# A change to a kernel

A Trainium2 kernel in Tile. Each change is traced through the code before it is run; then its result is given, and at the end why.

## The inputs

From the reference program:

~~~python
kernel_name = 'mk_macaron_d2_jaxref_r8_5292e3'
~~~

The reference program's inputs, by name, type and shape:

~~~text
L0_attn_x: float32 [2, 512, 512]
L0_attn_norm_w: float32 [512]
L0_attn_in_proj_w: float32 [18560, 512]
L0_attn_conv_w: float32 [10240, 4]
L0_attn_conv_b: float32 [10240]
L0_attn_dt_bias: float32 [128]
L0_attn_A_log: float32 [128]
L0_attn_Dp: float32 [128]
L0_attn_gnorm_w: float32 [8192]
L0_attn_out_proj_w: float32 [512, 8192]
L0_ffn_w1: int32 [5504, 64]
L0_ffn_s1: float32 [11008]
L0_ffn_w2: int32 [5504, 64]
L0_ffn_s2: float32 [11008]
L0_ffn_w3: int32 [5504, 64]
L0_ffn_s3: float32 [11008]
L1_attn_Wq: float32 [512, 512]
L1_attn_Wk: float32 [128, 512]
L1_attn_Wv: float32 [128, 512]
L1_attn_Wo: float32 [512, 512]
L1_ffn_Wq: float32 [64, 512]
L1_ffn_Wr: float32 [48, 64]
L1_ffn_aux_keys: float32 [128, 64]
L1_ffn_aux_values: float32 [128, 512]
L1_ffn_Wvd: float32 [32, 512]
L1_ffn_Wvu: float32 [512, 32]
L1_ffn_Wu1: float32 [128, 512]
L1_ffn_bu1: float32 [128]
L1_ffn_Wu2: float32 [1, 128]
L1_ffn_bu2: float32 [1]
L1_ffn_gate_w1: float32 []
L1_ffn_gate_bias: float32 []
L1_ffn_log_rel: float32 [128]
~~~

## The kernel

This version passes the check below. Parts that the changes do not touch are left out, as marked.

~~~python
from contextlib import ExitStack, contextmanager
import numpy as np
import concourse.bacc as bacc
import concourse.bass as bass
import concourse.tile as tile
from concourse import mybir
from concourse.bass_utils import run_bass_kernel_spmd as run_spmd
F32 = mybir.dt.float32
BF16 = mybir.dt.bfloat16
F32R = mybir.dt.float32r
I32 = mybir.dt.int32
AF = mybir.ActivationFunctionType
ALU = mybir.AluOpType
AX = mybir.AxisListType
P = 128
NB, S, D = 2, 512, 512
NT = NB * S // P
NC = S // P
KD = D // P
# ... lines 20 to 24 left out
    tiles = [(k[4 * i : 4 * i + 4], [(n, 0, P)]) for n, k in enumerate(kinds) for i in range(2)]
# ... lines 26 to 33 left out
NH, HP, NG = 128, 64, 8
# ... lines 35 to 40 left out
class Step:
    def __init__(self, g, b, q):
        self.g, self.b, self.q = g, b, q
        self.ct = g * PAIRS + q
        self.h0 = 2 * self.ct
        self.n = f"{self.ct}_{b}"
    def after(self):
        g, b = divmod(NB * self.g + self.b + 1, NB)
        return (g, b) if g < NG else None
class Memory:
    def __init__(self, k, n, pool, work):
        self.k, self.nc, self.n, self.pool, self.work = k, k.nc, n, pool, work
        self.hT, self.start, self.turn = k.norm_parts(f"m{n}", self.half, lazy=True)
        self.steps = k.norm_steps
        self.mv, self.rstd = k.norm_values
# ... lines 56 to 62 stand in the diff
    def half(self, t, h):
        x = self.k.x[t]
        self.nc.vector.scalar_tensor_tensor(
            out=x, in0=h, scalar=0.5, in1=x, op0=ALU.mult, op1=ALU.add
        )
        return h
    def spread(self):
        nc, n, lv = self.nc, self.n, self.u
# ... lines 71 to 76 stand in the diff
        nc.tensor.matmul(pt, lhsT=self.k.ones, rhs=tot, start=True, stop=True)
        nc.vector.tensor_scalar(
            out=tot, in0=pt, scalar1=1.0 / (NB * S), scalar2=1e-6, op0=ALU.mult, op1=ALU.add
        )
        nc.vector.reciprocal(tot, tot)
        nc.vector.tensor_scalar(
            out=lv, in0=lv, scalar1=tot, scalar2=0.5, op0=ALU.mult, op1=ALU.mult
        )
    def learn(self, b):
        nc, n, m = self.nc, self.n, self.m
        pz = self.k.ps("dd", [P, S], f"pmz{n}_{b}")
        for k in range(KD):
            nc.tensor.matmul(
                pz, lhsT=m["m_wu1"][:, k, :], rhs=self.hT[b][:, k, :],
                start=k == 0, stop=k == KD - 1,
            )
        z, th = self.work("acc", f"mz{n}_{b}"), self.work("th", f"mt{n}_{b}")
        nc.scalar.activation(z, pz, AF.Identity, bias=m["m_cols"][:, 0:1])
        self.th[b] = z, th
    def gelu(self, b):
        nc, (z, th) = self.nc, self.th[b]
        nc.vector.tensor_tensor(out=th, in0=z, in1=z, op=ALU.mult)
        nc.vector.tensor_scalar(
            out=th, in0=th, scalar1=0.044715, scalar2=1.0, op0=ALU.mult, op1=ALU.add
        )
        nc.vector.tensor_tensor(out=th, in0=th, in1=z, op=ALU.mult)
        nc.scalar.activation(th, th, AF.Tanh, scale=float(np.sqrt(2.0 / np.pi)))
    def learned(self, b):
        nc, n, m = self.nc, self.n, self.m
        z, th = self.th.pop(b)
# ... lines 107 to 113 stand in the diff
                start=True, stop=True,
# ... lines 115 to 123 stand in the diff
                start=k == 0, stop=k == KD - 1,
            )
        q = self.q[b] = self.work("q", f"mq{n}_{b}")[:BOT]
# ... lines 127 to 133 stand in the diff
    def score(self, b, c):
        nc, n, m = self.nc, self.n, self.m
        t = b * NC + c
        cs = slice(c * P, (c + 1) * P)
        ps = self.k.ps("y", [P, 2, NSLOT], f"psc{n}_{t}")
        nc.tensor.matmul(ps[:, 0, :], lhsT=self.rq[b][:, cs], rhs=m["rk"], start=True, stop=True)
        nc.tensor.matmul(ps[:, 1, :], lhsT=self.q[b][:, cs], rhs=m["m_keys"], start=True, stop=True)
        sc, at, rest = (
            self.pool.tile([P, NSLOT], F32, tag=x, name=f"{x}{n}_{t}", bufs=1 + (x == "at"))
            for x in ("sc", "at", "rest")
        )
        for i, (dst, size) in enumerate(((sc, RDIM), (at, BOT))):
            nc.vector.scalar_tensor_tensor(
                out=dst, in0=ps[:, i, :], scalar=1.0 / float(np.sqrt(size)), in1=m["rel"],
                op0=ALU.mult, op1=ALU.add,
            )
        top = self.pool.tile([P, 8], F32, tag="top", name=f"top{n}_{t}", bufs=2)
        nc.vector.max(out=top, in_=sc)
        nc.vector.match_replace(out=rest, in_to_replace=top, in_values=sc, imm_value=-3e38)
        nc.vector.tensor_tensor(out=rest, in0=rest, in1=sc, op=ALU.is_equal)
        nc.vector.scalar_tensor_tensor(
            out=at, in0=rest, scalar=-BIG, in1=at, op0=ALU.mult, op1=ALU.add
        )
        nc.vector.tensor_reduce(out=top[:, 0:1], in_=at, axis=AX.X, op=ALU.max, negate=True)
        nc.scalar.activation(
            at, at, AF.Exp, bias=top[:, 0:1], accum_out=self.sums[:, t : t + 1]
        )
        self.at[t] = at
    def weight(self, b, c):
# ... lines 163 to 208 stand in the diff
        nc = self.nc
        self.const = ctx.enter_context(tc.tile_pool(name="const", bufs=1))
        self.xpool = ctx.enter_context(tc.tile_pool(name="xpool", bufs=1))
        self.dram = ctx.enter_context(
            tc.tile_pool(name="scratch", bufs=1, space=bass.MemoryType.DRAM)
        )
        masks = self.const.tile([P, 4, P], F32, name="masks")
        nc.sync.dma_start(out=masks, in_=a["masks"])
        self.ident = masks[:, 0, :]
        self.upper = masks[:, 1, :]
        self.below = masks[:, 2, :]
        self.ones = masks[:, 3, :]
        self.eps = self.const.tile([P, 2], F32, name="eps")
        nc.vector.memset(self.eps[:, 0:1], EPS)
        nc.vector.memset(self.eps[:, 1:2], 4.0 * EPS)
        self.npool = ctx.enter_context(tc.tile_pool(name="npool", bufs=1))
        self.x = [
            self.xpool.tile([P, D], F32, name=f"x{t}", tag=f"x{t}") for t in range(NT)
# ... lines 227 to 233 left out
    def ssm_const(self):
# ... lines 235 to 237 left out
        ):
            self.sc = pool
            self.small = pool.tile([P, 80 * 5 + 2 * NPT + KD], F32, name="small")
            self.later = pool.tile([P, S], F32, name="later")
            self.bias = pool.tile([P, 2, NH], F32, name="bias")
# ... lines 243 to 260 left out
    def ps(self, tag, shape, name):
        if tag not in self.psum:
            tag = "s"
        return self.psum[tag].tile(shape, F32, tag=tag, name=name)
# ... lines 265 to 268 left out
    def w2(self, src, name):
        t = self.w2pool.tile([P, D], F32, tag="w2", name=name)
        self.nc.sync.dma_start(out=t, in_=src)
        return t
    def norm_parts(self, tag, each=None, gain=None, lazy=False):
        nc, pool = self.nc, self.npool
        mv = pool.tile([P, NT, 2], F32, tag="mv", name=f"mv_{tag}", bufs=2)
        rstd = pool.tile([P, NT], F32, tag="rstd", name=f"rstd_{tag}", bufs=2)
        new = lambda b: self.xpool.tile([P, KD, S], F32, tag=f"hT{b}", name=f"hT{b}_{tag}")
        hT = [None if lazy else new(b) for b in range(NB)]
# ... lines 279 to 284 left out
        def root(t, to):
            nc.scalar.activation(
                rstd[:, t:to], mv[:, t:to, 1], AF.Sqrt, bias=self.eps[:, 0:1]
            )
        def centre(t):
            r = rstd[:, t : t + 1]
            h = pool.tile([P, D], F32, tag="h", name=f"h_{tag}{t}", bufs=3)
            nc.vector.tensor_scalar(
                out=h, in0=self.x[t], scalar1=mv[:, t, 0:1], scalar2=r,
                op0=ALU.subtract, op1=ALU.mult,
            )
            done[t] = h if each is None else each(t, h)
        def start(t):
# ... lines 298 to 300 left out
            nc.vector.reciprocal(r, r)
            centre(t)
        def over(t, to):
            nc.vector.reciprocal(rstd[:, t:to], rstd[:, t:to])
        self.norm_steps = stats, root, over, centre
        def turn(t, bank="tr"):
            h = done.pop(t)
            pt = self.ps(bank, [P, KD, P], f"hps_{tag}{t}")
            for k in range(KD):
                nc.tensor.transpose(pt[:, k, :], h[:, k * P : (k + 1) * P], self.ident)
            c = t % NC
            if hT[t // NC] is None:
                hT[t // NC] = new(t // NC)
            dst = hT[t // NC][:, :, c * P : (c + 1) * P]
            if gain is None:
                nc.scalar.copy(dst, pt)
            else:
                nc.vector.tensor_tensor(
                    out=dst, in0=pt, in1=gain.unsqueeze(2).to_broadcast([P, KD, P]), op=ALU.mult
# ... lines 320 to 335 left out
    def unpack_in(self, pool, which, ht):
# ... lines 337 to 340 left out
        sc = pool.tile([P, KD, P], F32, tag="sc", name=f"sc{which}_{ht}", bufs=3)
        for half in range(2):
            rows = slice(half * 64, half * 64 + 64)
            nc.sync.dma_start(out=wi[rows], in_=q)
            nc.sync.dma_start(out=sc[rows], in_=s[half].partition_broadcast(64))
# ... lines 346 to 349 left out
        nc.vector.tensor_tensor(out=wt, in0=wi, in1=sc, op=ALU.mult)
        return wt
    def unpack_out(self, pool, ht):
        nc = self.nc
        wi = pool.tile([P, D], I32, tag="wi", name=f"wi2_{ht}", bufs=3)
        sc = pool.tile([P, D], F32, tag="sc", name=f"sc2_{ht}", bufs=3)
        nc.sync.dma_start(out=wi, in_=self.a["q2"][ht])
        for qd in range(4):
            rows = slice(qd * 32, qd * 32 + 32)
            nc.sync.dma_start(
                out=sc[rows], in_=self.a["s2"][ht, qd].partition_broadcast(32)
# ... lines 361 to 367 left out
        wt = self.w2pool.tile([P, D], F32, tag="w2", name=f"w2_{ht}")
        nc.vector.tensor_tensor(out=wt, in0=wi, in1=sc, op=ALU.mult)
        return wt
    def ffn_norm(self, n):
        hT, _, turn = self.norm_parts(f"f{n}")
        return hT, self.norm_steps, turn
    def ffn(self, n, then=None, during=None):
# ... lines 375 to 379 left out
        def weight(which, ht):
            if first:
                t = (
                    self.unpack_out(pool, ht)
                    if which == 2
                    else self.unpack_in(pool, which, ht)
                )
                keep = self.dram.tile(
                    list(t.shape), F32, name=f"keep{which}_{ht}", tag=f"k{which}_{ht}"
                )
                keeps.append((keep, t))
                self.kept[which, ht] = keep
                return t
            load = self.w2 if which == 2 else self.w
            return load(self.kept[which, ht], f"wk{which}_{ht}")
# ... lines 395 to 400 left out
        def product(dst, w, x, start=True, stop=True):
            for k in range(2):
                nc.tensor.matmul(
                    dst, lhsT=w[:, k, :], rhs=x[:, k, :],
                    start=start and k == 0, stop=stop and k == 1, skip_group_check=True,
                )
        def sums(ht):
            w1, w3 = weight(1, ht), weight(3, ht)
            lo, hi = slice(0, 2), slice(2, 4)
            if ht:
# ... lines 411 to 414 left out
                tt(s[:, lo], w3[:, lo], w3[:, hi], ALU.add)
                tt(s[:, hi], s[:, lo], w1[:, lo], ALU.subtract)
                tt(u[:, hi], w1[:, lo], w3[:, lo], ALU.subtract)
                tt(u[:, lo], w1[:, hi], s[:, hi], ALU.subtract)
# ... lines 419 to 429 left out
        def gated(g, a):
            th = self.early.tile([P, S], F32, tag="th", name="th", bufs=2)
            nc.scalar.activation(th, a, AF.Tanh, scale=0.5)
            nc.vector.scalar_tensor_tensor(
                out=g, in0=th, scalar=1.0, in1=a, op0=ALU.add, op1=ALU.mult
            )
        def begin(ht):
            w1, w3, s, u = ws[ht]
            g = act[ht]
            x, r2, r7 = st[ht] = tuple(
                self.ps(tag, [P, S], f"f{tag}{n}_{ht}") for tag in ("mm", "dd", "y")
            )
            product(x, w1[:, :2], hT[0][:, :2], stop=False)
            nc.scalar.copy(g[:, 0, :], x)
            product(r2, w1[:, 2:], hT[0][:, 2:])
        def begun(ht):
            g = act[ht]
            tt(g[:, 0, :], st[ht][1], g[:, 0, :], ALU.add)
        def middle(ht):
# ... lines 449 to 451 left out
            product(x, s[:, 2:], T[1], start=False, stop=False)
            nc.scalar.copy(u2, x)
            product(r7, v[:, 2:], T[2], stop=False)
            product(x, s[:, :2], T[0], start=False, stop=False)
            nc.scalar.copy(u4, x)
            gated(act[ht][:, 0, :], act[ht][:, 0, :])
            tt(u4, r7, u4, ALU.add)
            st[ht] = x, r7, u2, u4
        def end(ht):
            w1, w3, s, u = ws.pop(ht)
            x, r7, u2, u4 = st.pop(ht)
            g = act[ht]
            product(x, u[:, :2], hT[1][:, 2:], start=False)
            product(r7, w3[:, 2:], T[3], start=False)
            gated(g[:, 1, :], x)
            tt(g[:, 1, :], g[:, 1, :], u4, ALU.mult)
            tt(u2, r7, u2, ALU.add)
            tt(g[:, 0, :], g[:, 0, :], u2, ALU.mult)
        with tc.tile_pool(name=f"ffn{n}", bufs=2) as pool, self.in_order():
            act = [
                pool.tile([P, NB, S], F32, tag=f"act{ht}", name=f"act{n}_{ht}", bufs=1)
# ... lines 473 to 478 left out
            U = [
                self.early.tile([P, 2, S], F32, tag=x, name=f"U{n}_{x}") for x in ("end", "whole")
# ... lines 481 to 496 left out
            sums(0)
            if first:
                self.load(1)
            p0 = banks(0, "mm" if first else "y", "dd" if first else "y")
            plain(0, 0, 0, *p0)
            if not first:
                plain(0, 0, 1, *p0)
                sums(1)
            for t in range(NC, NT):
# ... lines 506 to 511 left out
            over(NT - 1, NT)
            centre(NT - 1)
            if not first:
                begin(1)
            for t in range(NC + 1, NT):
# ... lines 517 to 521 left out
            p1 = banks(1, "mm", "dd")
            for i in range(2):
                plain(0, 1, i, *p1)
            tt(T[0], hT[1][:, :2], hT[0][:, :2], ALU.subtract)
            tt(T[1], hT[1][:, 2:], T[0], ALU.subtract)
            if first:
                sums(1)
            tt(T[2], hT[1][:, 2:], hT[1][:, :2], ALU.subtract)
            tt(T[3], hT[0][:, 2:], T[1], ALU.subtract)
# ... lines 531 to 533 left out
            w2.append(weight(2, 0))
            for ht in range(1, NHT):
# ... lines 536 to 538 left out
                if ht > 1:
                    end(ht - 1)
                keep()
                if ht + 1 < NHT:
                    sums(ht + 1)
                middle(ht)
                w2.append(weight(2, ht))
            keep()
            end(NHT - 1)
            parts = then() if then is not None else None
            if parts is not None:
                hT, start, turn = parts
            for t in range(NT):
                b, c = divmod(t, NC)
                po = self.ps("mm", [P, D], f"fo{n}_{t}")
                for ht in range(NHT):
                    nc.tensor.matmul(
                        po, lhsT=act[ht][:, b, c * P : (c + 1) * P], rhs=w2[ht],
                        start=ht == 0, stop=ht == NHT - 1,
                    )
                    if parts is not None:
                        during(t, ht, hT)
                if parts is not None and t > 0:
                    turn(t - 1)
                nc.vector.scalar_tensor_tensor(
                    out=self.x[t], in0=po, scalar=0.25, in1=self.x[t],
                    op0=ALU.mult, op1=ALU.add,
                )
                if parts is not None and t < NT - 1:
# ... lines 568 to 572 left out
    def ssm(self, hT, start, turn):
        tc, nc = self.tc, self.nc
        self.hT, self.start, self.turn = hT, start, turn
        with ExitStack() as ctx:
            self.sp = ctx.enter_context(tc.tile_pool(name="ssm", bufs=1))
            ctx.enter_context(self.banks("psum_s", tr=1, po=4, dd=1, mm=1, y=1))
            ctx.enter_context(self.in_order())
            self.steps = [
                Step(g, b, q) for g in range(NG) for b in range(NB) for q in range(PAIRS)
# ... lines 582 to 585 left out
    def ssm_norm(self):
# ... lines 587 to 589 left out
        nc.sync.dma_start(out=self.bias, in_=a["ssm_rows"].partition_broadcast(P))
# ... lines 591 to 596 left out
        ms = self.sc.tile([P, NT], F32, name="ms")
        def each(t, h):
            nc.gpsimd.tensor_tensor(out=self.x[t], in0=self.x[t], in1=h, op=ALU.add)
            sq = self.sc.tile([P, D], F32, tag="sqn", name=f"sqn{t}", bufs=2)
            m = ms[:, t : t + 1]
            nc.scalar.activation(sq, h, AF.Square, accum_out=m)
            nc.scalar.activation(m, m, AF.Sqrt, bias=self.eps[:, 0:1], scale=1.0 / D)
            nc.vector.reciprocal(m, m)
# ... lines 605 to 607 left out
    def dt_z(self, b):
        nc, (z, e, o) = self.nc, self.zeo
        bs = slice(b * NC, (b + 1) * NC)
# ... lines 611 to 617 left out
        nc.vector.tensor_tensor(
            out=z[:, bs, :], in0=pz, in1=self.bias[:, 0:1, :].to_broadcast([P, NC, NH]), op=ALU.add
        )
    def dt_exp(self, b):
        nc, (z, e, o) = self.nc, self.zeo
        bs = slice(b * NC, (b + 1) * NC)
        nc.scalar.activation(e[:, bs, :], z[:, bs, :], AF.Abs)
        nc.scalar.activation(e[:, bs, :], e[:, bs, :], AF.Exp, scale=-1.0)
    def dt_one(self, b):
        nc, (z, e, o) = self.nc, self.zeo
        bs = slice(b * NC, (b + 1) * NC)
        nc.vector.tensor_scalar(
            out=o[:, bs, :], in0=e[:, bs, :], scalar1=1.0, scalar2=None, op0=ALU.add
        )
    def dt_log(self, b):
        nc = self.nc
        bs = slice(b * NC, (b + 1) * NC)
        z, e, o = (v[:, bs, :] for v in self.zeo)
        nc.scalar.activation(self.dt[:, bs, :], o, AF.Ln)
        nc.vector.scalar_tensor_tensor(
            out=e, in0=o, scalar=-1.0, in1=e, op0=ALU.add, op1=ALU.subtract
        )
        nc.scalar.activation(o, self.dt[:, bs, :], AF.Exp, scale=-1.0)
    def dt_rest(self, b):
        nc = self.nc
        bs = slice(b * NC, (b + 1) * NC)
        z, e, o = (v[:, bs, :] for v in self.zeo)
        dt = self.dt[:, bs, :]
        nc.vector.tensor_tensor(out=e, in0=e, in1=o, op=ALU.mult)
        nc.vector.tensor_tensor(out=dt, in0=dt, in1=e, op=ALU.subtract)
    def a_dt(self, b):
        nc = self.nc
        bs = slice(b * NC, (b + 1) * NC)
        z, e, o = (v[:, bs, :] for v in self.zeo)
        dt = self.dt[:, bs, :]
        nc.vector.scalar_tensor_tensor(
            out=dt, in0=z, scalar=0.0, in1=dt, op0=ALU.max, op1=ALU.add
        )
        nc.vector.scalar_tensor_tensor(
            out=e, in0=dt, scalar=-1.0, in1=self.bias[:, 1:2, :].to_broadcast([P, NC, NH]),
            op0=ALU.mult, op1=ALU.mult,
        )
    def decay(self, b, name, tag):
        nc = self.nc
        bs = slice(b * NC, (b + 1) * NC)
        m = {"start": self.upper, "dt_end": self.below, "whole": self.ones}[name]
        pd = self.ps(tag, [P, NC, NH], f"pd_{name}{b}")
        nc.tensor.matmul(pd, lhsT=m, rhs=self.zeo[1][:, bs, :], start=True, stop=True)
        d = self.dec[name][:, bs, :]
        nc.scalar.activation(d, pd, AF.Exp)
        if name == "dt_end":
            nc.vector.tensor_tensor(out=d, in0=d, in1=self.dt[:, bs, :], op=ALU.mult)
    def row(self, b, i, tag):
# ... lines 671 to 673 left out
        pt = self.ps(tag, [P, NC, P], f"rt{i}_{b}")
        for c in range(NC):
            nc.tensor.transpose(pt[:, c, :], v[:, b * NC + c, :], self.ident)
        if b and i:
            to = self.early.tile([P, S], F32, tag="th", name=f"row{i}_{b}", bufs=2)
        else:
            to = to[:, b * NC : (b + 1) * NC, :].rearrange("p c t -> p (c t)")
        nc.vector.tensor_copy(to, pt.rearrange("p c t -> p (c t)"))
        nc.sync.dma_start(out=self.rows[b][:, i, :], in_=to)
    def ssm_setup(self, t, ht, hT):
        nc = self.nc
        if (t, ht) == (NC + 1, 1):
            self.hT = hT
            self.gw, self.sh, late = {}, {}, []
            self.rows = [
                self.dram.tile([NH, 2, S], F32, name=f"rows{b}", tag=f"rows{b}")
                for b in range(NB)
            ]
            z, e, o, self.dt, end, whole = (
                self.early.tile([P, NT, NH], F32, tag=x, name=x)
                for x in ("z", "e", "o", "dt", "end", "whole")
            )
            self.zeo = [z, e, o]
            self.dec = {"start": z, "dt_end": end, "whole": whole}
            self.wdt = self.w(self.a["w_in"][OT_DT], "wdt")
            nc.scalar.activation(self.bias[:, 1, :], self.bias[:, 1, :], AF.Exp)
# ... lines 700 to 702 left out
            self.group_b(0, 0, late, "dd")
            self.group_c(0, 0, late, "dd")
            for first, taps, end in late:
                first()
                taps()
                end()
# ... lines 709 to 712 left out
        elif (t, ht) == (NC + 3, 2):
            self.decay(0, "start", "y")
            self.row(0, 0, "tr")
        elif (t, ht) == (NC + 3, 4):
            self.decay(0, "whole", "y")
            self.decay(0, "dt_end", "dd")
        elif (t, ht) == (NC + 3, 6):
            self.row(0, 1, "tr")
    def setup_later(self, n, part):
        for at, f, *args in (
# ... lines 723 to 727 left out
            ((5, 2), self.decay, "start", "tr"),
            ((5, 3), self.row, 0, "tr"),
            ((6, 2), self.row, 1, "tr"),
            ((6, 3), self.decay, "dt_end", "tr"),
            ((7, 2), self.decay, "whole", "tr"),
        ):
            if at == (n, part):
                f(1, *args)
    def project(self, wt, b, name, tag="mm"):
# ... lines 737 to 742 left out
    def first_tap(self, p, ct, name):
        w = self.convw[:, ct, :]
        acc = self.early.tile([P, S], F32, tag="acc", name=f"acc_{name}", bufs=2)
        self.nc.scalar.activation(acc, p, AF.Identity, bias=w[:, 4:5], scale=w[:, 3:4])
        return p, w, acc, name
    def conv_taps(self, p, w, acc, name):
        for s in range(1, 4):
            self.nc.vector.scalar_tensor_tensor(
                out=acc[:, s:], in0=p[:, : S - s], scalar=w[:, 3 - s : 4 - s],
                in1=acc[:, s:], op0=ALU.mult, op1=ALU.add,
            )
        th = self.early.tile([P, S], F32, tag="th", name=f"th_{name}", bufs=2)
        self.nc.scalar.activation(th, acc, AF.Tanh)
        return th
    def silu(self, out, th, acc):
        self.nc.vector.scalar_tensor_tensor(
            out=out, in0=th, scalar=1.0, in1=acc, op0=ALU.add, op1=ALU.mult
# ... lines 760 to 764 left out
    def group_conv(self, g, b, late, tag, name, ot, ct, bufs):
# ... lines 766 to 771 left out
        def taps():
            sh["th" + name] = self.conv_taps(*c)
        def end():
            sh[name] = self.early.tile([P, S], F32, tag=name, name=n, bufs=bufs)
            self.silu(sh[name], sh["th" + name], c[2])
        late.append((first, taps, end))
    def group_b(self, g, b, late, tag="mm"):
        self.group_conv(g, b, late, tag, "BT", OT_B, NPT, 1)
    def group_c(self, g, b, late, tag="mm"):
        self.group_conv(g, b, late, tag, "CT", OT_C, NPT + NG, 2)
    def group_bt(self, g, b):
        nc, sh = self.nc, self.sh[g, b]
        pt = self.ps("tr", [P, NC, P], f"bt{g}_{b}")
        for c in range(NC - 1):
            nc.tensor.transpose(pt[:, c, :], sh["BT"][:, c * P : (c + 1) * P], self.ident)
        sh["Btok"] = self.sp.tile([P, NC - 1, P], F32, tag="Btok", name=f"Btok{g}_{b}", bufs=2)
        nc.scalar.copy(sh["Btok"], pt[:, : NC - 1, :])
    def group_cb(self, g, b, tag="tr"):
# ... lines 790 to 801 left out
    def within(self, cur):
# ... lines 803 to 807 left out
        for i in range(2):
            m = self.sp.tile([P, S], F32, tag="M", name=f"M{cur.n}_{i}", bufs=4)
            self.nc.vector.tensor_tensor_scan(
                out=m, data0=rows[:, i, 0, :], data1=self.later, initial=0.0,
                op0=ALU.add, op1=ALU.mult,
# ... lines 813 to 826 left out
    def gather(self, p2):
        if p2.q == 0:
            self.po = [self.ps("po", [P, D], f"po{p2.n}_{c}") for c in range(NC)]
        for c in range(NC):
            self.nc.tensor.matmul(
                self.po[c], lhsT=p2.yg[:, c * P : (c + 1) * P], rhs=self.wo[p2.ct],
                start=p2.q == 0, stop=p2.q == PAIRS - 1,
            )
    def period(self, n):
        nc, sp, a = self.nc, self.sp, self.a
        at = lambda i: self.steps[i] if 0 <= i < len(self.steps) else None
        cur, p1, p2 = at(n), at(n - 1), at(n - 2)
        late = []
        if p1 is not None:
# ... lines 841 to 843 left out
            nc.scalar.activation(v, p1.pg, AF.Tanh, scale=0.5)
            hc = sp.tile([P, NC, P], F32, tag="hc", name=f"hc{p1.n}", bufs=1)
            dt = self.dt[:, b * NC : b * NC + NC, h0 : h0 + 2]
            nc.vector.tensor_tensor(
                out=hc.rearrange(split, h=2), in0=p1.pt.rearrange(split, h=2),
# ... lines 849 to 851 left out
            for c in range(NC - 1):
                for i in range(2):
                    ch = slice(i * HP, (i + 1) * HP)
                    nc.scalar.mul(
                        hd[:, c, ch], p1.pt[:, c, ch],
# ... lines 857 to 859 left out
        if cur is not None:
# ... lines 861 to 864 left out
            p = self.project(self.gw[OT_HID + cur.ct], b, f"cp_h{cur.n}", "dd")
            after = cur.after()
            if after is not None and q == PAIRS - 3:
                self.group_b(*after, late)
            if after is not None and q == PAIRS - 2:
# ... lines 870 to 876 left out
            if n == 0:
                cur.pg = self.project(self.gw[cur.ct], b, f"pg{cur.n}")
                self.start(NT - 1)
            if n != 1:
                conv = self.first_tap(p, cur.ct, f"h{cur.n}")
            if n == 0 or late:
                th = self.conv_taps(*conv)
            if n == 0:
                self.group_bt(0, 0)
                self.turn(NT - 1, "po")
                self.group_cb(0, 0, "po")
# ... lines 888 to 893 left out
        if p1 is not None:
            pst = self.ps("tr", [P, NC, P], f"st{p1.n}")
# ... lines 896 to 902 left out
            for c in range(1, NC - 1):
                for i in range(2):
                    ch = slice(i * HP, (i + 1) * HP)
                    h = p1.h0 + i
                    nc.vector.scalar_tensor_tensor(
                        out=st[:, c, ch], in0=st[:, c - 1, ch],
                        scalar=self.dec["whole"][:, p1.b * NC + c, h : h + 1],
                        in1=pst[:, c, ch], op0=ALU.mult, op1=ALU.add,
# ... lines 911 to 913 left out
        for one in late:
            one[0]()
        if n == len(self.steps):
            centre(1)
        if p2 is not None:
            if n != len(self.steps):
                self.gather(p2)
            if p2.q == PAIRS - 1:
                pr = self.ps("tr", [P, NC], f"pr{p2.n}")
                for c in range(NC):
                    nc.tensor.matmul(
                        pr[:, c : c + 1], lhsT=p2.ssum[:, c * P : (c + 1) * P],
# ... lines 926 to 928 left out
                nc.scalar.activation(
                    r, pr, AF.Sqrt, bias=self.eps[:, 1:2], scale=1.0 / (PAIRS * P)
                )
                nc.vector.reciprocal(r, r)
        if cur is not None and after is not None:
# ... lines 934 to 937 left out
        if cur is not None:
            if n > 0:
                nc.scalar.activation(cur.M[1], cur.M[1], AF.Exp)
                self.setup_later(n, 1)
                if not late:
                    th = self.conv_taps(*conv)
            for one in late:
                one[1]()
# ... lines 946 to 948 left out
            self.silu(cur.hid, th, conv[2])
        if n == len(self.steps) + 1:
            for c in range(NC):
                x = self.x[p2.b * NC + c]
                nc.vector.scalar_tensor_tensor(
                    out=x, in0=self.po[c], scalar=r[:, c : c + 1], in1=x,
                    op0=ALU.mult, op1=ALU.add,
                )
        elif p2 is not None and p2.q == PAIRS - 1:
            for half in range(2):
                add = self.early.tile([P, 2, D], F32, tag="ez"[half], name=f"add{p2.n}_{half}", bufs=1)
                for i in range(2):
                    c = 2 * half + i
                    nc.scalar.mul(add[:, i, :], self.po[c], r[:, c : c + 1])
                    x = self.x[p2.b * NC + c]
                    nc.gpsimd.tensor_tensor(out=x, in0=x, in1=add[:, i, :], op=ALU.add)
        self.setup_later(n, 2)
        if p1 is not None:
# ... lines 967 to 987 left out
            nc.vector.scalar_tensor_tensor(
                out=p1.yg, in0=p1.hid, scalar=self.skip[:, p1.ct : p1.ct + 1], in1=py,
                op0=ALU.mult, op1=ALU.add,
# ... lines 991 to 995 left out
            else:
                sq = sp.tile([P, S], F32, tag="sq", name=f"sq{p1.n}", bufs=1)
                nc.scalar.activation(sq, p1.yg, AF.Square)
                nc.gpsimd.tensor_tensor(out=self.ssum, in0=self.ssum, in1=sq, op=ALU.add)
# ... lines 1000 to 1004 left out
        for one in late:
            one[2]()
        if n == len(self.steps):
            centre(2)
            turn(0)
            turn(1, "mm")
            centre(3)
        elif n == len(self.steps) + 1:
            self.normed[2](2, "dd")
            self.normed[2](3, "mm")
# ... lines 1015 to 1018 left out
        if cur is not None:
            if n:
                cur.pg = self.project(self.gw[cur.ct], b, f"pg{cur.n}")
            cur.pt = self.ps("tr", [P, NC, P], f"ht{cur.n}")
            for c in range(NC):
                nc.tensor.transpose(
                    cur.pt[:, c, :], cur.hid[:, c * P : (c + 1) * P], self.ident
# ... lines 1026 to 1028 left out
    def memory_setup(self, pool):
        with self.tc.tile_pool(name="mem_made", bufs=1) as made:
            self.memory_constants(pool, made)
    def memory_constants(self, pool, made):
        nc, a = self.nc, self.a
        m = self.m = {}
        for name, shape in (
            ("m_wq", [P, KD, BOT]), ("m_wr", [BOT, RDIM]), ("m_keys", [BOT, NSLOT]),
            ("m_vals", [P, KD, NSLOT]), ("m_wvd", [P, KD, VB]), ("m_wvu", [VB, D]),
            ("m_wu1", [P, KD, P]), ("m_cols", [P, 2]),
        ):
            at = made if name in ("m_vals", "m_wvd", "m_wvu") else pool
            m[name] = at.tile(shape, F32, name=name)
# ... lines 1042 to 1044 left out
        sc = m["sc"] = pool.tile([P, 3], F32, name="m_sc")
        nc.sync.dma_start(out=sc, in_=a["m_sc"].partition_broadcast(P))
        nc.vector.tensor_scalar(out=sc, in0=sc, scalar1=0.5, scalar2=None, op0=ALU.mult)
        p = self.ps("tr", [P, S], "p_rk")
# ... lines 1049 to 1053 left out
        p = self.ps("tr", [P, S], "p_vd")
        for k in range(KD):
            nc.tensor.matmul(
                p[:VB, :NSLOT], lhsT=m["m_wvd"][:, k, :], rhs=m["m_vals"][:, k, :],
                start=k == 0, stop=k == KD - 1,
            )
        vd = made.tile([VB, NSLOT], F32, name="m_vd")
        nc.scalar.copy(vd, p[:VB, :NSLOT])
        p = self.ps("tr", [P, D], "p_vu")
        nc.tensor.matmul(p, lhsT=vd, rhs=m["m_wvu"], start=True, stop=True)
        m["slots"] = pool.tile([P, D], F32, name="m_slots")
        nc.scalar.copy(m["slots"], p)
    def memory(self, then):
        with self.tc.tile_pool(name="mem0", bufs=1) as pool:
            m = Memory(
                self, 0, pool, lambda tag, name: pool.tile([P, S], F32, tag=tag, name=name, bufs=2)
            )
            for t in range(NT):
# ... lines 1072 to 1087 stand in the diff
                for t in range(NT):
                    m.add(t)
                    stats(t)
                    if t % NC == NC - 1:
                        root(t + 1 - NC, t + 1)
                    if t == NC:
                        over(0, NC)
                        for one in range(NC):
                            if one == NC - 1:
                                turn(0)
                            centre(one)
                        for one in range(1, NC):
                            turn(one)
                over(NC, NT)
                for t in range(NC, NT - 1):
                    centre(t)
                return hT, turn, centre
    def begin_last(self, pool):
        pairs = {}
        def work(tag, name):
            if tag == "wT":
                return pool.tile([P, S], F32, name=name)
            if self.tail is not None:
                return self.tail.tile([P, S], F32, name=name)
            if tag in ("acc", "q"):
                pair = self.ap.tile([P, 2, S], F32, tag="r2", name=name, bufs=2)
                pairs["th" if tag == "acc" else "rq"] = pair[:, 1, :]
                return pair[:, 0, :]
            return pairs.pop(tag)
        self.last, self.tail = Memory(self, 1, pool, work), None
    def end_last(self):
        m = self.last
        stats, root, over, centre = m.steps
        with self.in_order():
# ... lines 1122 to 1146 stand in the diff
        self.ws = {t: self.w(a["a_wqk"][t], f"a_wqk{t}") for t in (4, 0, 1, 2, 3)}
        self.rope = pool.tile([P, 4, S], F32, name="rope")
        nc.sync.dma_start(out=self.rope, in_=a["rope"])
        self.future = pool.tile([P, S], F32, name="future")
        nc.sync.dma_start(out=self.future, in_=a["a_future"])
        self.spread = pool.tile([P, 7, P], F32R, name="spread")
        self.pick = pool.tile([P, 8, P], F32R, name="pick")
        nc.gpsimd.dma_start(out=self.spread, in_=a["a_spread"])
        nc.gpsimd.dma_start(out=self.pick, in_=a["a_pick"])
        self.awo = [self.w2(a["a_wo"][k], f"a_wo{k}") for k in range(KD)]
        self.mask = pool.tile([P, 2, P], BF16, name="mask")
        nc.gpsimd.tensor_copy(self.mask[:, 0, :], self.ident)
        nc.gpsimd.tensor_scalar(
            out=self.mask[:, 1, :], in0=self.below, scalar1=-BIG, scalar2=None, op0=ALU.mult
        )
        self.V = [pool.tile([P, NC, AKV, 32], F32, name=f"V{b}") for b in range(NB)]
# ... lines 1163 to 1168 left out
    def attention(self, hT, *norm):
        self.hT = hT
        with self.tc.tile_pool(name="attn", bufs=1) as pool:
            self.ap = pool
            self.q2 = [pool.tile([P, NB, S], F32R, name=f"q2_{t}") for t in range(8)]
            self.k2 = [
                [pool.tile([P, NB, S], F32R, name=f"k2_{t}{i}") for i in range(2)]
# ... lines 1176 to 1180 left out
    def attend(self, turn, centre):
# ... lines 1182 to 1185 left out
        def measure(n=1):
            for one in ahead[:n]:
                self.maxima(0, 0, *one)
            del ahead[:n]
        for n in range(len(first) + 2):
            if n > 1:
                self.rotated(*first[n - 2])
            p = self.ps("pq", [P, S], f"pqk_{n}") if n < len(first) else None
            rot = self.ps("pq", [P, S], f"prot_{n}") if 0 < n <= len(first) else None
# ... lines 1195 to 1201 left out
            if n == 0:
                centre(NT - 1)
# ... lines 1204 to 1228 left out
        def at(n, f, *args):
            job(*divmod(n, NC), f, *args)
        for c in range(NC):
            at(37 + 2 * c, self.out_turn, 0, c, 0, KD)
            at(38 + 2 * c, self.out_product, 0, c, 0, KD, "s")
            at(38 + 2 * c, stats, c)
            at(46 + c, centre, c)
            at(47 + c, m.turn, c)
            at(56 + 2 * c - (c == 3), m.score, 0, c)
            at(57 + 2 * c - (c == 3), m.weight, 0, c)
        at(45, root, 0, NC)
        jobs[divmod(46, NC)].insert(0, (over, (0, NC)))
        for n, f in ((51, m.learn), (52, m.query), (53, m.gelu), (54, m.route), (55, m.learned)):
            at(n, f, 0)
# ... lines 1243 to 1246 left out
        tiles = [(b, t) for b in range(NB) for t in range(8)]
# ... lines 1248 to 1254 left out
        for n, (b, t, j) in enumerate(steps):
            to = tiles[n // NC + 1] if n // NC + 1 < len(tiles) else None
            for one in order[j]:
                if one == "weights":
                    self.weights_of(b, t, j)
                elif one == "weigh":
                    if n:
                        self.weigh(*steps[n - 1])
                elif one == "normalise":
                    if n:
                        self.normalise(*tiles[n // NC - 1])
                elif to:
                    self.maxima(*to, *one)
# ... lines 1268 to 1274 left out
        pt = self.ps("s", [P, NC, P], "pot_last")
        oT = self.ap.tile([P, NC, P], F32, tag="oT", name="oT_last", bufs=3)
        for c in range(NC):
            o = self.O[1][:, c].rearrange("p t d -> p (t d)")
            self.nc.tensor.transpose(pt[:, c, :], o[:, k * P :], self.ident)
        self.nc.scalar.copy(oT, pt)
        for c in range(NC):
            self.out_product(1, c, k, KD, "mx", {k: oT[:, c, :]})
    def parts(self, hi, lo, x):
        self.nc.scalar.copy(hi, x)
        self.nc.vector.tensor_tensor(out=lo, in0=x, in1=hi, op=ALU.subtract)
    def qk(self, b, u, half, p=None):
        nc, pool = self.nc, self.ap
        if half == 0:
            self.st[b, u] = {"p": self.ps("s", [P, S], f"pqk{u}_{b}") if p is None else p}
# ... lines 1290 to 1308 left out
    def rotate(self, b, u, p=None):
        nc = self.nc
        st = self.st[b, u]
        p = self.ps("s", [P, S], f"prot{u}_{b}") if p is None else p
        for i, x in enumerate(st["parts"]):
            nc.tensor.matmul(p, lhsT=self.spread[:, 0, :], rhs=x, start=i == 0, stop=i == 1)
# ... lines 1315 to 1317 left out
        nc.gpsimd.tensor_tensor(out=r[:, 0, :], in0=r[:, 0, :], in1=r[:, 1, :], op=ALU.add)
    def rotated(self, b, u):
# ... lines 1320 to 1327 left out
        nc.gpsimd.tensor_tensor(out=lo, in0=r[:, 0, :], in1=hi, op=ALU.subtract)
        st["rparts"] = hi, lo
    def spread_out(self, b, u, n, tag):
# ... lines 1331 to 1333 left out
        if u < 4:
            for i, x in enumerate(parts):
                nc.tensor.matmul(
                    pd, lhsT=self.spread[:, 1 + 2 * n + i, :], rhs=x, start=i == 0, stop=i == 1
# ... lines 1338 to 1341 left out
        nc.tensor.matmul(pd, lhsT=self.spread[:, 5 + half, :], rhs=parts[i], start=True, stop=True)
# ... lines 1343 to 1353 left out
    def maxima(self, b, t, first, *tiles):
        nc = self.nc
        ps = [self.ps("mx", [P, S], f"s{b}_{t}_{tiles[0]}_{first + y}") for y in range(2)]
        at, o = {}, 0
        for i in tiles:
            at[i] = slice(o, o + (i + 1) * P)
            o += (i + 1) * P
        for i in tiles:
            for y in range(2):
                rows = slice(32 * (first + y), 32 * (first + y) + 32)
                nc.tensor.matmul(
                    ps[y][:, at[i]], lhsT=self.q2[t][rows, b, i * P : (i + 1) * P],
# ... lines 1366 to 1368 left out
        for y in range(2):
            s = first + y
            for i in tiles:
                nk = (i + 1) * P
                junk = self.ap.tile([P, S], F32, tag="junk", name=f"j{b}_{t}_{i}_{s}", bufs=2)
                nc.vector.tensor_tensor_reduce(
                    out=junk[:, :nk], in0=ps[y][:, at[i]], in1=self.future[:, S - nk :],
                    scale=1.0, scalar=-3e38, op0=ALU.add, op1=ALU.max,
                    accum_out=self.tops[i][:, s, t : t + 1],
                )
    def turn_maxima(self, b, t):
        nc = self.nc
        pt = self.ps("s", [P, NC, P], f"pm{b}_{t}")
        for i, top in enumerate(self.tops):
            nc.tensor.transpose(pt[:, i, :], top.rearrange("p s r -> p (s r)"), self.ident)
        mT = self.mT[b, t] = self.ap.tile([P, S], F32R, tag="mT", name=f"mT{b}_{t}", bufs=2)
        nc.vector.tensor_scalar(
            out=mT, in0=pt.rearrange("p c t -> p (c t)"), scalar1=-1.0, scalar2=None, op0=ALU.mult
        )
    def weights_of(self, b, t, j):
# ... lines 1389 to 1391 left out
        ps = [self.ps("pq", [P, 2, S], f"w{b}_{t}_{j}_{x}") for x in range(2)]
# ... lines 1393 to 1413 left out
    def weigh(self, b, t, j):
# ... lines 1415 to 1417 left out
        w = self.wt.pop((b, t, j))
# ... lines 1419 to 1428 left out
    def normalise(self, b, t):
        nc = self.nc
        pt = self.ps("s", [P, NC, 4, 32], f"po{b}_{t}")
        for c in range(NC):
            nc.tensor.transpose(
                pt[:, c, :, :].rearrange("p s d -> p (s d)"), self.oraw[:, c * P : (c + 1) * P],
# ... lines 1435 to 1439 left out
        nc.vector.reciprocal(r, pt[:, :, :, HD])
        nc.vector.tensor_tensor(
            out=self.O[b][:, :, t, :].rearrange("p c (s d) -> p c s d", d=HD),
            in0=pt[:, :, :, :HD],
            in1=r.unsqueeze(3).to_broadcast([P, NC, 4, HD]), op=ALU.mult,
        )
    def out_turn(self, b, c, k0, k1):
        nc = self.nc
        o = self.O[b][:, c].rearrange("p t d -> p (t d)")
        pt = self.ps("s", [P, KD, P], f"pot{b}_{c}_{k0}")
        for k in range(k0, k1):
            nc.tensor.transpose(pt[:, k, :], o[:, k * P : (k + 1) * P], self.ident)
# ... lines 1452 to 1454 left out
        nc.scalar.copy(oT[:, k0:k1, :], pt[:, k0:k1, :])
    def out_product(self, b, c, k0, k1, tag, oT=None):
        nc = self.nc
        oT = oT or {k: self.oT[b, c][:, k, :] for k in range(k0, k1)}
        po = self.ps(tag, [P, D], f"pao{b}_{c}_{k0}")
        for k in range(k0, k1):
            nc.tensor.matmul(po, lhsT=oT[k], rhs=self.awo[k], start=k == k0, stop=k == k1 - 1)
        xt = self.x[b * NC + c]
        nc.vector.tensor_tensor(out=xt, in0=po, in1=xt, op=ALU.add)
    def store(self):
        for t in range(NT):
            self.nc.sync.dma_start(out=self.out[t * P : (t + 1) * P, :], in_=self.x[t])
def body(tc, a, out):
    with ExitStack() as ctx:
        k = Kernel(tc, ctx, a, out)
        four = {"tr": 2, "mm": 2, "dd": 2, "y": 2}
# ... lines 1471 to 1476 left out
        with k.banks("psum_e", dd=2, y=2, tr=2, mm=2):
# ... lines 1478 to 1481 left out
        with tc.tile_pool(name="mem1", bufs=1) as pool:
            k.begin_last(pool)
            with k.banks("psum_b", pq=2, mx=2, av=1, s=1):
# ... lines 1485 to 1530 left out
def layout(v):
    a = {"x": v["L0_attn_x"].reshape(NB * S, D), "masks": masks()}
# ... lines 1533 to 1540 left out
    w = by_hidden(np.concatenate([w, w], axis=1).reshape(D, HID).T)
    a["q2"] = w.reshape(NHT, P, D)
    s = np.repeat(v["L0_ffn_s2"], 2).reshape(D, HID // 32).T
    s = by_hidden(s, 32)
    a["s2"] = s.reshape(NHT, 4, D)
    a["w_in"] = w_tiles(v["L0_attn_in_proj_w"])
    a["w_out"] = v["L0_attn_out_proj_w"].T.reshape(NPT, P, D)
# ... lines 1548 to 1572 left out
    q = v["L1_attn_Wq"].reshape(AH, HD, D)[order].reshape(AH * HD, D)
# ... lines 1574 to 1579 left out
    a["a_wo"] = v["L1_attn_Wo"].T.reshape(AH, HD, D)[order].reshape(KD, P, D)
# ... lines 1581 to 1583 left out
def kernel(**inputs):
# ... lines 1585 to 1593 left out
    out = nc.dram_tensor("out_0_dram", (NB * S, D), F32, kind="ExternalOutput").ap()
# ... lines 1595 to 1597 left out
    return r.results[0]["out_0_dram"].reshape(NB, S, D)
~~~

## The check

Each version is built for the chip and then run in the instruction-level simulator with its race detector on. The run must end, and the outputs must be finite and agree with the reference within bounds. A version can fail by a data race, a semaphore race, a deadlock, NaN or inf, wrong values, a read of memory that it has not written, or a refusal by the build. The simulator fills memory that was never written with NaN and refuses most reads of bytes that still belong to an earlier tile. Tile gives a tile its slot at its first write; tiles of one tag take their slots in the order in which the code first writes them, while other ready work may be reordered; a deadlock over slots is found when the kernel is built.

## Change 1, to the kernel above

~~~diff
--- before.py
+++ after.py
@@ -56,7 +56,7 @@
         self.sums = pool.tile([P, NT], F32, name=f"wsum{n}")
         self.u = pool.tile([P, NT], F32, name=f"u{n}")
         self.g = pool.tile([P, NT], F32, name=f"gate{n}")
-        self.th, self.q, self.rq, self.at, self.wT = {}, {}, {}, {}, {}
+        self.th, self.q, self.rq, self.at, self.wT, self.po = {}, {}, {}, {}, {}, {}
     @property
     def m(self):
         return self.k.m
@@ -71,6 +71,8 @@
         nc.vector.tensor_tensor(out=lv, in0=self.mv[:, :, 1], in1=self.rstd, op=ALU.mult)
         nc.vector.tensor_tensor(out=lv, in0=lv, in1=self.rstd, op=ALU.mult)
         nc.scalar.activation(lv, lv, AF.Ln, bias=self.k.ones[:, 0:1])
+    def mean(self):
+        nc, n, lv = self.nc, self.n, self.u
         tot = self.pool.tile([P, 1], F32, name=f"tot{n}")
         nc.vector.tensor_reduce(out=tot, in_=lv, axis=AX.X, op=ALU.add)
         pt = self.k.ps("y", [P, 1], f"ptot{n}")
@@ -107,7 +109,7 @@
         nc.vector.scalar_tensor_tensor(
             out=th, in0=th, scalar=1.0, in1=z, op0=ALU.add, op1=ALU.mult
         )
-        pl = self.k.ps("y", [P, NC], f"pl{n}_{b}")
+        pl = self.k.ps("dd", [P, NC], f"pl{n}_{b}")
         for c in range(NC):
             nc.tensor.matmul(
                 pl[:, c : c + 1], lhsT=th[:, c * P : (c + 1) * P], rhs=m["m_cols"][:, 1:2],
@@ -115,9 +117,9 @@
             )
         g = self.g[:, b * NC : (b + 1) * NC]
         nc.scalar.activation(g, pl, AF.Tanh, bias=m["sc"][:, 0:1], scale=0.25)
-    def query(self, b):
+    def query(self, b, tag="mm"):
         nc, n, m = self.nc, self.n, self.m
-        pq = self.k.ps("dd", [P, S], f"pmq{n}_{b}")
+        pq = self.k.ps(tag, [P, S], f"pmq{n}_{b}")
         for k in range(KD):
             nc.tensor.matmul(
                 pq[:BOT], lhsT=m["m_wq"][:, k, :], rhs=self.hT[b][:, k, :],
@@ -127,7 +129,7 @@
         nc.scalar.copy(q, pq[:BOT])
     def route(self, b):
         nc, n, m, q = self.nc, self.n, self.m, self.q[b]
-        pr = self.k.ps("dd", [P, S], f"pmr{n}_{b}")
+        pr = self.k.ps("tr", [P, S], f"pmr{n}_{b}")
         nc.tensor.matmul(pr[:RDIM], lhsT=m["m_wr"], rhs=q, start=True, stop=True)
         rq = self.rq[b] = self.work("rq", f"mrq{n}_{b}")[:RDIM]
         nc.scalar.copy(rq, pr[:RDIM])
@@ -163,46 +165,52 @@
         nc, n = self.nc, self.n
         if c == 0:
             self.wT[b] = self.work("wT", f"mw{n}_{b}")
-        pw = self.k.ps("dd", [P, P], f"pmw{n}_{b}_{c}")
+        pw = self.k.ps("tr", [P, P], f"pmw{n}_{b}_{c}")
         nc.tensor.transpose(pw, self.at.pop(b * NC + c), self.k.ident)
         nc.scalar.copy(self.wT[b][:, c * P : (c + 1) * P], pw)
-    def gate(self, b):
+    def gate(self, b, end=None):
         nc, m = self.nc, self.m
         bs = slice(b * NC, (b + 1) * NC)
         g, sums = self.g[:, bs], self.sums[:, bs]
-        nc.vector.tensor_scalar(
-            out=g, in0=g, scalar1=1.0, scalar2=1.25, op0=ALU.add, op1=ALU.mult
-        )
-        nc.vector.tensor_tensor(out=g, in0=g, in1=self.u[:, bs], op=ALU.add)
-        for one, two, op0, op1 in (
-            (0.0, 5.0, ALU.max, ALU.min),
-            (0.5, 1.0 / 1.5, ALU.subtract, ALU.mult),
-            (0.0, 1.0, ALU.max, ALU.min),
-        ):
-            nc.vector.tensor_scalar(out=g, in0=g, scalar1=one, scalar2=two, op0=op0, op1=op1)
-        nc.scalar.activation(g, g, AF.Tanh, bias=m["sc"][:, 2:3], scale=m["sc"][:, 1:2])
-        nc.vector.reciprocal(sums, sums)
-        nc.vector.tensor_scalar(
-            out=g, in0=g, scalar1=1.0, scalar2=0.5, op0=ALU.add, op1=ALU.mult
-        )
-        nc.vector.scalar_tensor_tensor(
-            out=g, in0=g, scalar=0.05, in1=g, op0=ALU.is_ge, op1=ALU.mult
-        )
-        nc.vector.scalar_tensor_tensor(
-            out=g, in0=g, scalar=0.5, in1=sums, op0=ALU.mult, op1=ALU.mult
-        )
-    def add(self, t):
-        nc = self.nc
+        if end is not True:
+            nc.vector.tensor_scalar(
+                out=g, in0=g, scalar1=1.0, scalar2=1.25, op0=ALU.add, op1=ALU.mult
+            )
+            nc.vector.tensor_tensor(out=g, in0=g, in1=self.u[:, bs], op=ALU.add)
+            for one, two, op0, op1 in (
+                (0.0, 5.0, ALU.max, ALU.min),
+                (0.5, 1.0 / 1.5, ALU.subtract, ALU.mult),
+                (0.0, 1.0, ALU.max, ALU.min),
+            ):
+                nc.vector.tensor_scalar(out=g, in0=g, scalar1=one, scalar2=two, op0=op0, op1=op1)
+            nc.scalar.activation(g, g, AF.Tanh, bias=m["sc"][:, 2:3], scale=m["sc"][:, 1:2])
+            nc.vector.tensor_scalar(
+                out=g, in0=g, scalar1=1.0, scalar2=0.5, op0=ALU.add, op1=ALU.mult
+            )
+            nc.vector.scalar_tensor_tensor(
+                out=g, in0=g, scalar=0.05, in1=g, op0=ALU.is_ge, op1=ALU.mult
+            )
+        if end is not False:
+            nc.vector.reciprocal(sums, sums)
+            nc.vector.scalar_tensor_tensor(
+                out=g, in0=g, scalar=0.5, in1=sums, op0=ALU.mult, op1=ALU.mult
+            )
+    def product(self, t, tag="mm"):
         b, c = divmod(t, NC)
-        po = self.k.ps("mm", [P, D], f"pmo{self.n}_{t}")
-        nc.tensor.matmul(
+        po = self.po[t] = self.k.ps(tag, [P, D], f"pmo{self.n}_{t}")
+        self.nc.tensor.matmul(
             po, lhsT=self.wT[b][:, c * P : (c + 1) * P], rhs=self.m["slots"],
             start=True, stop=True,
         )
+    def to_x(self, t):
         x = self.k.x[t]
-        nc.vector.scalar_tensor_tensor(
-            out=x, in0=po, scalar=self.g[:, t : t + 1], in1=x, op0=ALU.mult, op1=ALU.add
-        )
+        self.nc.vector.scalar_tensor_tensor(
+            out=x, in0=self.po.pop(t), scalar=self.g[:, t : t + 1], in1=x,
+            op0=ALU.mult, op1=ALU.add,
+        )
+    def add(self, t):
+        self.product(t)
+        self.to_x(t)
 class Kernel:
     def __init__(self, tc, ctx, a, out):
         self.tc, self.nc, self.a, self.out = tc, tc.nc, a, out
@@ -1072,16 +1080,29 @@
                 m.start(t)
                 m.turn(t)
             m.spread()
-            for b in range(NB):
-                m.learn(b)
-                m.gelu(b)
-                m.query(b)
-                m.route(b)
-                m.learned(b)
-                for c in range(NC):
-                    m.score(b, c)
-                    m.weight(b, c)
-                m.gate(b)
+            m.mean()
+            m.query(0)
+            m.route(0)
+            m.score(0, 0)
+            m.query(1)
+            m.learn(0)
+            m.score(0, 1)
+            m.weight(0, 0)
+            m.route(1)
+            m.learn(1)
+            m.gelu(0)
+            m.learned(0)
+            for c in range(2, NC):
+                m.score(0, c)
+                m.weight(0, c - 1)
+            m.weight(0, NC - 1)
+            m.gate(0)
+            m.gelu(1)
+            m.learned(1)
+            for c in range(NC):
+                m.score(1, c)
+                m.weight(1, c)
+            m.gate(1)
             with self.in_order():
                 hT, _, turn = then()
                 stats, root, over, centre = self.norm_steps
@@ -1122,25 +1143,40 @@
             for t in range(NC, NT):
                 stats(t)
             root(NC, NT)
+            for t in range(NC):
+                m.product(t, "y" if t < 2 else "mm")
             over(NC, NT)
             for t in range(NC, NT):
                 centre(t)
                 m.turn(t)
-        m.spread()
-        m.query(1)
-        m.route(1)
-        m.learn(1)
-        for c in range(NC):
-            m.score(1, c)
-            m.weight(1, c)
-        m.gelu(1)
-        m.learned(1)
-        m.gate(0)
-        for t in range(NC):
-            m.add(t)
-        m.gate(1)
-        for t in range(NC, NT):
-            m.add(t)
+                if t == NC + 1:
+                    m.spread()
+            m.mean()
+            m.query(1, "dd")
+            m.gate(0)
+            for t in range(NC):
+                m.to_x(t)
+            m.route(1)
+            m.score(1, 0)
+            m.score(1, 1)
+            m.learn(1)
+            m.weight(1, 0)
+            m.score(1, 2)
+            m.weight(1, 1)
+            m.gelu(1)
+            m.score(1, 3)
+            m.weight(1, 2)
+            m.learned(1)
+            m.product(NC)
+            m.gate(1, False)
+            m.product(NC + 1)
+            m.weight(1, 3)
+            m.gate(1, True)
+            for t in range(NC, NT):
+                if t > NC + 1:
+                    m.product(t, "y")
+            for t in range(NC, NT):
+                m.to_x(t)
     def attention_setup(self, pool):
         nc, a = self.nc, self.a
         self.wv = self.w(a["a_wv"], "a_wv")
~~~

### Trace

1. Hunks, in order.
- `Memory.__init__`: adds the dict `self.po`.
- `spread`: cut in two. The Ln part stays. The new `mean` holds the reduce, the `ones` matmul into `ps("y")` named `ptot`, the reciprocal and the scaling of `lv = self.u`.
- `learned`: `pl` moves from tag "y" to "dd".
- `query`: tag becomes an argument, default "mm" (was "dd").
- `route` and `weight`: "dd" becomes "tr".
- `gate`: gains `end`. None does both halves, False the tanh half, True the reciprocal of `sums` and the final product.
- `add`: split into `product` (PSUM tile kept in `self.po[t]`) and `to_x` (reads and pops it).
- `memory`: the two batches are interleaved.
- `end_last`: products 0 to 3 are issued early, into "y" for t < 2 and "mm" otherwise. `spread` moves inside the centre loop. `mean`, `query(1, "dd")`, `gate(0)`, `to_x(0..3)` and the rest follow, all now under `in_order()`.

2. Names. `mean` unpacks `nc, n, lv` itself, and `pool`, `k` and `u` exist on `Memory`. `product` uses `self.m["slots"]` through the property. `Memory.po` and `Kernel.po` belong to different objects. The generator in `score` and the `at` dict are unchanged. Nothing is undefined.

3. `gate` arithmetic. Before: tanh, reciprocal of `sums`, (g+1)·0.5, threshold, g·0.5·sums. After: the reciprocal comes after the threshold, and the two touch different tiles. `gate(1, False)` then `gate(1, True)` runs each operation once, and `gate(b)` with None passes both `is not True` and `is not False`. The values are the same. `gate(1, True)` follows `score(1, 3)`, which writes the last column of `sums`.

4. `memory`, SBUF slots. `work` gives 2 slots per tag. "q": `query(0)`, `query(1)`. "rq": `route(0)`, `route(1)`. "acc" and "th": `learn(0)`, `learn(1)`. That is two tiles each, so nothing waits. "at" has 2: scores 0 and 1 fill both, `weight(0, 0)` frees one before score 2, `weight(0, 1)` frees one before score 3, and `weight(0, 2)` and `weight(0, 3)` come before `gate(0)`. In batch 1 each score is followed by its weight. "sc" and "rest" have one slot, and each is finished inside its own `score`. This closes.

5. `memory`, PSUM. `ptot` is read by the `tensor_scalar` in `mean` before any score. Each of `pq`, `pr`, `pz`, `pl`, `ps` and `pw` is evacuated in the method that writes it. `add(t)` does product then `to_x` at once. No PSUM tile is held over another method there, so even one slot per tag would do.

6. Jobs in `attend`. The banks are `pq=2, mx=2, av=1, s=1`, so "mm", "dd", "tr" and "y" all fall to "s" by `if tag not in self.psum`. The changed tags lead to the same single slot, and each tile is evacuated in its method. Harmless.

7. `end_last`, sources of the early products. `wT[0]` is written by the jobs at 57 + 2c, `m["slots"]` in the setup. Both precede the matmuls. The `x[0..3]` updates come at `to_x`. The norm of tiles 4 to 7 reads `x[4..7]` only, so the delay does not disturb it.

8. `spread` inside the loop at t = NC+1 = 5. It reads all of `mv` and `rstd`. `root(NC, NT)` and `over(NC, NT)` have completed columns 4 to 7 in code order, and batch 0 was done in the jobs. `centre` only reads `rstd`. Values correct.

9. `end_last`, PSUM held tiles. After the product loop:
- "y": `pmo1_0`, `pmo1_1`;
- "mm": `pmo1_2`, `pmo1_3`.
None has been read. The only reader is `to_x`, through `in0=self.po.pop(t)`. `m.turn(4..7)` uses its default "tr" and evacuates there. `spread` takes no PSUM.

10. Next is `m.mean()`: `pt = self.k.ps("y", [P, 1], ...)`, a third "y" tile. Does a slot come free first? With two "y" slots it needs the release of `pmo1_0` or `pmo1_1`, that is `to_x(0)` or `to_x(1)`.

11. Could a reordering rescue it? `to_x(0)` reads `self.g[:, 0:1]` after `gate(0)`. `gate(0)` does `in1=self.u[:, bs]`. `self.u` is scaled by the last `tensor_scalar` of `mean`, whose `scalar1=tot` comes from `in0=pt`. The chain is ptot matmul → tot → u → gate(0) → to_x(0) → release of y → ptot matmul. The links up to `to_x(0)` are data dependences, and tiles of one tag take their slots in the order in which the code first writes them, so no order of ready work breaks the cycle. It does not rest on what `in_order()` does.

12. How many "y" slots are there? The bank call around `end_last` lies in left-out lines. The printed settings with a "y" give y=2 (`four`, `psum_e`) and y=1 (`psum_s`). If it ran under `psum_b`, all tags would share the single slot "s", and the second product would already be stuck. Only three or more "y" slots would escape. The change itself treats "mm" as full, since it sends `query(1)` to "dd". Later it puts products 4, 5 in "mm" and 6, 7 in "y", which fits two slots each.

13. The rest of `end_last`, supposing it got past. `to_x(0..3)` frees "y" and "mm". The scores use "y", each read at once. "at" runs score 0, 1, weight 0, score 2, weight 1, score 3, weight 2, weight 3: at most two live. `product(4)` and `product(5)` take "mm", and their `wT[1]` columns 0 and 1 were written by `weight(1, 0)` and `weight(1, 1)`. `product(6)` and `product(7)` take "y" after all scores, following `weight(1, 2)` and `weight(1, 3)`. Two slots suffice.

14. Bank hazards: no two live tiles share a bank, and in `Memory` every matmul uses `start=True` or a full k loop. `pl` uses `start=True` per column in one bank, which clears only bits, and no column accumulates further. The Trainium skill's PSUM page says `first_mm` clears bits and not data, so the four columns stay intact.

15. Weighing: the only fault is the slot cycle on "y" in `end_last`, certain on every schedule with two "y" slots and found while building. The remaining doubt is the unseen bank count. The forecast is a deadlock over slots.

Verdict before the run: it deadlocks (chance of passing: 14 in 100).

### Result

The version deadlocked.

~~~text
DeadlockException: Deadlock detected!
Tile ptot1_18439 (needed by I-18440, InstMatmult from kernel.py::79) is waiting for a slot of tag 'y' of pool 'psum_c_y' (bufs=2); all of that tag's slots are held by pmo1_0_18388, pmo1_1_18390.
If the tiles on a line above must be live at the same time, raise bufs= for their tag or give some of them another tag.
  line 1631, in kernel: with tile.TileContext(nc) as tc:
~~~

## Trying a fix

Steps 10 and 11 found this cycle. The message's `ptot1_18439` waits at `I-18440`, the matmul of `mean`, while `pmo1_0_18388` and `pmo1_1_18390` hold both slots. Its `bufs=2` for tag 'y' of `psum_c_y` settles step 12's doubt. `ptot` needs a tag without held products: "dd".

~~~diff
--- before.py
+++ after.py
@@ -76,5 +76,5 @@
         tot = self.pool.tile([P, 1], F32, name=f"tot{n}")
         nc.vector.tensor_reduce(out=tot, in_=lv, axis=AX.X, op=ALU.add)
-        pt = self.k.ps("y", [P, 1], f"ptot{n}")
+        pt = self.k.ps("dd", [P, 1], f"ptot{n}")
         nc.tensor.matmul(pt, lhsT=self.k.ones, rhs=tot, start=True, stop=True)
         nc.vector.tensor_scalar(
~~~

No early product holds "dd", so `ptot` can be written, `mean` can finish, and `gate(0)` and `to_x` release "y" and "mm" before `score` and `product(4)`. In "dd", `ptot`, `pmq`, `pz` and `pl` are each evacuated in their own method, also in `memory`; no PSUM is added. A second fault hidden in the reordered tail or in left-out lines remains possible, but the printed slot counts close. Chance of passing: 88 in 100.

The patched version passed the check.

The run confirms that the slot cycle is gone and that the check finds no second fault behind it; the patched version was not run on a chip. The patch cures the fault: the early products and the cut of `spread` stay, and only `ptot` moves. It gives up nothing of the change, though in `end_last` `ptot` now shares the slots of "dd" with `pmq`, `pz` and `pl`. In `memory`, `pmq` is in "mm", the default of `query`, so there `ptot` shares "dd" with `pz` and `pl` alone. The slot counts of "dd" and "mm" around `end_last` are not printed, so the try rested on left-out lines for them; the pass shows that they suffice.

## Why change 1 failed

A tile cannot wait for a slot whose release depends on that tile; the rule comes from the code's data chain and the build's message. Before the change, `m.spread()` stood before any `add` in the code, and each product took tag "mm" while `ptot` took "y", so no product held a slot that `ptot` needed.

On a chip. The build stops while the instructions are being ordered, so no program exists and nothing reaches a chip.

The trace in hindsight. The forecast was right. Steps 9 to 11 decided it, and they hold. Step 12 rested on left-out lines, since the bank call around `end_last` is not printed; it inferred two slots from the printed settings and from the change's own placing of tiles, and the message bears that out. The later slot counts of step 13 are consistent with the patched version, which keeps those lines. Step 7 leaves out the `- (c == 3)` in the jobs: `weight(0, 3)` stands at 62, not at 63, which does not alter its conclusion.

To carry over. When a tile's first write is moved ahead of code on which its last use depends, count the held slots per tag and check that nothing on the way to that last use needs a new slot of a tag whose slots such tiles all hold.
